# A change to a kernel

A Trainium2 kernel in raw Bass. Each change is traced through the code before it is run; then its result is given, and at the end why.

## The inputs

From the reference program:

~~~python
kernel_name = 'mk_seq_preln_d4_jaxref_r8_83fd7d'
~~~

The reference program's inputs, by name, type and shape:

~~~text
L0_attn_x: float32 [1, 2048, 128]
L0_attn_qkv_w: float32 [128, 384]
L0_attn_qkv_b: float32 [384]
L0_attn_rq_w: float32 [128, 32]
L0_attn_rq_b: float32 [32]
L0_attn_rkv_w: float32 [128, 64]
L0_attn_rkv_b: float32 [64]
L0_attn_rout_w: float32 [32, 128]
L0_attn_rout_b: float32 [128]
L0_attn_out_w: float32 [128, 128]
L0_attn_out_b: float32 [128]
L0_attn_gl_w: float32 [8, 1]
L0_attn_gr_w: float32 [8, 1]
L0_ffn_w_gate: float32 [352, 128]
L0_ffn_w_up: float32 [352, 128]
L0_ffn_w_down: float32 [128, 352]
L1_attn_Wq: float32 [128, 128]
L1_attn_Wk: float32 [128, 128]
L1_attn_Wv: float32 [128, 128]
L1_ffn_rw1: float32 [128, 128]
L1_ffn_rb1: float32 [128]
L1_ffn_rw2: float32 [128, 8]
L1_ffn_rb2: float32 [8]
L1_ffn_we1: float32 [8, 128, 512]
L1_ffn_be1: float32 [8, 512]
L1_ffn_we2: float32 [8, 512, 128]
L1_ffn_be2: float32 [8, 128]
L2_attn_Wq: float32 [128, 128]
L2_attn_Wk: float32 [128, 128]
L2_attn_Wv: float32 [128, 128]
L2_attn_Wo: float32 [128, 128]
L2_attn_q_scale: float32 [16]
L2_attn_k_scale: float32 [16]
L2_ffn_wqkv: float32 [2, 128, 1536]
L2_ffn_q_scale: float32 [2, 64]
L2_ffn_k_scale: float32 [2, 64]
L2_ffn_wo: float32 [2, 512, 128]
L2_ffn_ln_g: float32 [2, 128]
L2_ffn_ln_b: float32 [2, 128]
L2_ffn_w1: float32 [2, 128, 682]
L2_ffn_b1: float32 [2, 682]
L2_ffn_w2: float32 [2, 341, 128]
L2_ffn_b2: float32 [2, 128]
L3_attn_in_proj_w: float32 [772, 128]
L3_attn_conv_w: float32 [512, 4]
L3_attn_conv_b: float32 [512]
L3_attn_dt_bias: float32 [4]
L3_attn_A_log: float32 [4]
L3_attn_D: float32 [4]
L3_attn_norm_w: float32 [256]
L3_attn_out_proj_w: float32 [128, 256]
L3_attn_dec_w: float32 [3, 128]
L3_attn_dec_b: float32 [3]
L3_ffn_router_weight: float32 [128, 16]
L3_ffn_gate_up_proj: float32 [16, 128, 128]
L3_ffn_gate_up_proj_bias: float32 [16, 128]
L3_ffn_down_proj: float32 [16, 64, 128]
L3_ffn_down_proj_bias: float32 [16, 128]
~~~

## The kernel

This version passes the check below. Parts that the changes do not touch are left out, as marked.

~~~python
from contextlib import ExitStack
import numpy as np
import concourse.bass as bass
from concourse import mybir
F32 = mybir.dt.float32
BF16 = mybir.dt.bfloat16
ALU = mybir.AluOpType
ACT = mybir.ActivationFunctionType
AX = mybir.AxisListType
P = 128
S = 2048
NT = S // P
CH = 512
NC = S // CH
H = 16
HD = P // H
# ... lines 17 to 20 left out
QK_ROWS = TERMS * HD
QKM_ROWS = QK_ROWS + 3
# ... lines 23 to 25 left out
    def sb(self, name, shape, dt=F32):
        return self.ctx.enter_context(self.nc.sbuf_tensor(f"{self.name}_{name}", shape, dt))
    def ps(self, name, cols=CH, dt=F32):
        return self.ctx.enter_context(self.nc.psum_tensor(f"{self.name}_{name}", [P, cols], dt))
    def sem(self, name):
        s = self.nc.alloc_semaphore(name=f"{self.name}_{name}")
        self.sems.append(s)
        return s
# ... lines 34 to 61 left out
def build_constants(nc, g):
    st = Stage(nc, "const")
    made = st.sem("made")
    count = [0]
    with st.block() as block:
        @block.gpsimd
        def _(pool):
# ... lines 69 to 72 left out
            def fill(t, v):
                chain(nc.gpsimd.memset(t, v))
            def keep(t, op, base, cm, step, value, n=P):
                chain(nc.gpsimd.affine_select(out=t, in_=t, compare_op=op, fill=value, base=base,
                                              pattern=[[step, n]], channel_multiplier=cm))
# ... lines 78 to 83 left out
            chain(nc.gpsimd.affine_select(out=g.spread[:].rearrange("p s (h d) -> p s h d", d=HD),
                                          in_=g.spread[:].rearrange("p s (h d) -> p s h d", d=HD),
                                          compare_op=ALU.not_equal, fill=1.0, base=0,
                                          pattern=[[-1, P // H], [-(P // H), H], [0, HD]], channel_multiplier=1))
            fill(g.blockdiag[:], 1.0)
            v = g.blockdiag[:].rearrange("p (h d) -> p h d", d=HD)
            for base, cm, step in ((0, 1, -HD), (HD - 1, -1, HD)):
                chain(nc.gpsimd.affine_select(out=v, in_=v, compare_op=ALU.is_ge, fill=0.0, base=base,
                                              pattern=[[step, H], [0, HD]], channel_multiplier=cm))
# ... lines 93 to 104 left out
    st = Stage(nc, "loadx")
# ... lines 106 to 113 left out
    st = Stage(nc, "storex")
# ... lines 115 to 121 left out
def layernorm_transpose(nc, g, name, keep_rows=None, normalise=True, src=None, shifted=False):
    st = Stage(nc, name)
    X = g.X if src is None else src
# ... lines 125 to 134 left out
    with st.block() as block:
# ... lines 136 to 142 left out
        def rows(dve):
# ... lines 144 to 190 left out
def query_block(kind, at):
    return at % 4 * 4 + at // 4 if kind == "causal" else at
def attention_plan(kind):
    def keys(at):
        qb = query_block(kind, at)
# ... lines 196 to 201 left out
def attention_core(nc, g, name, kind, scale, ahead, pair_at):
    a_plan, b_plan = attention_plan(kind)
    NA, NB = len(a_plan), len(b_plan)
    LEAD = max(2, round(NA * ahead))
    LEAD = max(2, round(NA * ahead))
    st = Stage(nc, name)
    qh = [st.sb(f"qh{i}", [P, S], BF16) for i in range(4)]
    kh = [st.sb(f"kh{i}", [P, S], BF16) for i in range(4)]
    vh = [st.sb(f"vh{i}", [P, NT, 32]) for i in range(2)]
    prob = [st.sb(f"prob{i}", [P, 2 * CH]) for i in range(4)]
    oh = [st.sb(f"oh{i}", [P, CH]) for i in range(4)]
    npart = 5
    mpart = st.sb("mpart", [P, NT, npart])
# ... lines 215 to 219 left out
    psA = [st.ps(f"psA{i}") for i in range(3)]
    psB = [st.ps(f"psB{i}", 2 * CH) for i in range(2)]
    psV = st.ps("psV")
# ... lines 223 to 226 left out
    a_scored = st.sem("a_scored")
# ... lines 228 to 232 left out
    b_scored = st.sem("b_scored")
    b_exped = st.sem("b_exped")
    pv_done = st.sem("pv_done")
    o_copied = st.sem("o_copied")
    o_stored = [st.sem(f"o_stored{i}") for i in range(4)]
    def mask_of(kb, place, by_query):
        qb = query_block(kind, place)
# ... lines 240 to 246 left out
    part = {}
    seen = [0] * NT
    for n, pieces in enumerate(a_plan):
        for qb, kb, nb, at in pieces:
# ... lines 251 to 254 left out
    for u, pieces in enumerate(b_plan):
        for kb, qb, nb, at in pieces:
            last_of_chunk[qb // 4] = (u, at)
    first_of_chunk = {}
    for u, pieces in reversed(list(enumerate(b_plan))):
        for kb, qb, nb, at in reversed(pieces):
            first_of_chunk[qb // 4] = (u, at)
    with st.block() as block:
# ... lines 263 to 307 left out
        def _(pool):
            for b in range(4):
                nc.gpsimd.memset(kh[b][:], 1.0).then_inc(preset, 1)
            for p in range(2):
                nc.gpsimd.memset(vh[p][:], 0.0).then_inc(preset, 1)
            pool.wait_ge(preset, 6)
            for p in range(2):
                nc.gpsimd.memset(vh[p][:, :, HD:HD + 1], 1.0).then_inc(preset, 1)
            nc.gpsimd.memset(mpart[:], -3.0e38).then_inc(preset, 1)
            nc.gpsimd.memset(mb[:], 0.0).then_inc(preset, 1)
            def lay_v(h):
                wait(pool, pv_done, (h - 1).count(NB))
                nc.gpsimd.tensor_copy(vh[h.k % 2][:, :, 0:HD], g.V[:, :, bass.ds(h.count(HD), HD)]).then_inc(vh_ready, 1)
# ... lines 321 to 327 left out
        def _(pe):
            def a_unit(h, n):
# ... lines 330 to 333 left out
                wait(pe, a_reduced, h.count(NA, held_since(n, 3, NA)))
                for qb, kb, nb, at in a_plan[n]:
                    ins = nc.tensor.matmul(psA[n % 3][:, at * P:(at + nb) * P], qh[b][0:QK_ROWS, qb * P:(qb + 1) * P],
                                           kh[b][0:QK_ROWS, kb * P:(kb + nb) * P], start=True,
                                           stop=not any(mask_of(kb + i, qb, True) for i in range(nb)),
                                           skip_group_check=True)
# ... lines 340 to 344 left out
                ins.then_inc(a_scored, 1)
            def transpose_m(h):
                wait(pe, m_step, (h + 1).count(6))
                nc.tensor.transpose(psM, mb[:].rearrange("p a b -> p (a b)"), g.identb[:]).then_inc(mT_written, 1)
            def b_unit(h, u):
# ... lines 350 to 352 left out
                wait(pe, b_exped, h.count(NB, held_since(u, 2, NB)))
                for kb, qb, nb, at in b_plan[u]:
                    ins = nc.tensor.matmul(psB[u % 2][:, at * P:(at + nb) * P], kh[b][0:QKM_ROWS, kb * P:(kb + 1) * P],
                                           qh[b][0:QKM_ROWS, qb * P:(qb + nb) * P], start=True,
                                           stop=not any(mask_of(kb, qb + i, False) for i in range(nb)),
                                           skip_group_check=True)
# ... lines 359 to 363 left out
                ins.then_inc(b_scored, 1)
            def pv(h, u):
                p = h.k % 2
                if u == 0:
                    wait(pe, vh_ready, (h + 1).count(1))
                    wait(pe, o_copied, h.count(1))
                wait(pe, b_exped, h.count(NB, u + 1))
# ... lines 371 to 375 left out
                ins.then_inc(pv_done, 1)
            tail = range((NB - 1) // 2 * 2, NB)
            def step(h, first=False, next_two=2):
                a_units = [(1, n) for n in range(LEAD, NA)] if next_two >= 1 else []
                turn_at = len(a_units)
                a_units += [(2, n) for n in range(LEAD)] if next_two == 2 else []
                total, done, active = max(NA, len(a_units)), 0, 0
                turn_unit = 0 if turn_at == 0 and next_two else None
                def more_maxima():
                    nonlocal done, active
                    active += 1
                    quota = total * active // (2 * NB - 2 * (turn_at > 0))
                    while done < min(quota, len(a_units)):
                        if done == turn_at and turn_unit is None:
                            return
                        a_unit(h + a_units[done][0], a_units[done][1])
                        done += 1
                for u in range(NB):
# ... lines 394 to 396 left out
                    if u == 1 and not first:
                        for v in tail:
                            pv(h - 1, v)
                    if pair_at == "odd" and u % 2 and u > 1:
                        pv(h, u - 3)
                        pv(h, u - 2)
                    elif u % 2 == 0 and u and (pair_at == "even" or u == NB - 1):
# ... lines 404 to 409 left out
                    if turn_unit is None and done >= turn_at and next_two:
                        turn_unit = u + 1
                while done < len(a_units):
                    a_unit(h + a_units[done][0], a_units[done][1])
                    done += 1
            pe.wait_ge(preset, 10)
            for n in range(NA):
                a_unit(Head(0), n)
            transpose_m(Head(0))
            for n in range(LEAD):
                a_unit(Head(1), n)
            step(Head(0), first=True)
# ... lines 422 to 430 left out
        def _(act):
            def copy_o(h):
                b = h.k % 4
                wait(act, pv_done, (h + 1).count(NB))
                wait(act, o_stored[b], h.turn(128))
                nc.scalar.activation(oh[b][:], psV[:], ACT.Copy).then_inc(o_copied, 1)
            def step(h, first=False):
                for u in range(NB):
                    wait(act, b_scored, h.count(NB, u + 1))
                    wait(act, pv_done, h.count(NB, held_since(u, 4, NB)))
                    n = sum(x[2] for x in b_plan[u]) * P
                    nc.scalar.activation(prob[u % 4][:, 0:n], psB[u % 2][:, 0:n], ACT.Exp, scale=scale).then_inc(b_exped, 1)
                    if u == 1 and not first:
                        copy_o(h - 1)
            step(Head(0), first=True)
# ... lines 446 to 454 left out
        def _(dve):
            def maxima(h):
                for n in range(NA):
                    wait(dve, a_scored, h.count(NA, n + 1))
                    for qb, kb, nb, at in a_plan[n]:
                        k = part[n, at]
                        ins = nc.vector.tensor_reduce(mpart[:, qb, k:k + 1], psA[n % 3][:, at * P:(at + nb) * P],
                                                      AX.X, ALU.max)
                    ins.then_inc(a_reduced, 1)
                wait(dve, a_reduced, (h + 1).count(NA))
# ... lines 465 to 469 left out
                chain(nc.vector.tensor_reduce(mrow[:], mpart[:], AX.X, ALU.max))
# ... lines 471 to 474 left out
                chain(nc.vector.tensor_copy(mb[:, 1, :], mrest[:]))
                chain(nc.vector.tensor_tensor(mb[:, 2, :], mrest[:], mb[:, 1, :], ALU.subtract))
                wait(dve, mT_written, (h + 1).count(1))
                wait(dve, m_loaded, h.count(48))
                nc.vector.tensor_copy(mT[:], psM[0:3 * NT, :]).then_inc(mT_ready, 1)
            dve.wait_ge(preset, 10)
            maxima(Head(0))
# ... lines 482 to 494 stand in the diff
    mrow, mrest = st.sb("mrow", [P, NT]), st.sb("mrest", [P, NT])
    mb = st.sb("mb", [P, P // NT, NT], BF16)
    mT = [st.sb(f"mT{i}", [3 * NT, P], BF16) for i in range(2)]
# ... lines 498 to 515 stand in the diff
        if h + 1 < H:
            slots += [("scores", h + 1, n) for n in range(GAP, LEAD)]
# ... lines 518 to 531 stand in the diff
                        lo, nj = copy + 3 * HD * i, 3 if i < 2 else 2
                        sp.dma_start(qa[b][lo:lo + nj * HD, :], g.qparts[i:i + 1, heads, :]
                                     .broadcast_to([nj, HD, S])).then_inc(qa_loaded[b], 16)
                    sp.dma_start(ka[b][copy:copy + 6 * HD, :], g.kparts[h:h + 1].broadcast_to([2, 3 * HD, S])).then_inc(qa_loaded[b], 16)
                    sp.dma_start(ka[b][copy + 6 * HD:copy + 8 * HD, :], g.kparts[h, 0:2 * HD]).then_inc(qa_loaded[b], 16)
# ... lines 537 to 543 stand in the diff
                                 .broadcast_to([3, HD, S])).then_inc(qh_loaded[b], 16)
                if h == 0:
                    sp.wait_ge(ones_set, 3)
                sp.dma_start(kh[b][0:QK_ROWS, :], g.kparts[h:h + 1].broadcast_to([3, 3 * HD, S])).then_inc(qh_loaded[b], 16)
            def load_m(h):
                sp.wait_ge(a_freed, turned_by[h])
                for i in range(3):
                    sp.dma_start(qh[h % 3][QK_ROWS + i:QK_ROWS + i + 1, :].rearrange("o (t j) -> o t j", j=P),
                                 mT[h % 2][i * NT:(i + 1) * NT, :]).then_inc(m_loaded[h % 2], 16)
            def store_o(h):
                b = h % 2
                sp.wait_ge(o_copied, h + 1)
# ... lines 556 to 577 left out
        def _(pool):
            tt, copy = nc.gpsimd.tensor_tensor, nc.gpsimd.tensor_copy
            steps = [0]
            def lay_v(h):
                if h >= 2:
                    pool.wait_ge(pv_done, NT * (h - 1))
                copy(vh[h % 2][:, :, 0:HD], g.V[:, :, h * HD:(h + 1) * HD]).then_inc(vh_ready, 1)
            def chain(ins):
                ins.then_inc(split_step, 1)
                steps[0] += 1
                pool.wait_ge(split_step, steps[0])
            def split_maxima(h):
                pool.wait_ge(negm_ready, h + 1)
                if h:
                    pool.wait_ge(a_scored, turned_by[h - 1])
                m = negm[h % 2]
                chain(copy(mb[:, 0, :], m[:]))
# ... lines 595 to 600 stand in the diff
            pool.wait_ge(v_zeroed, 2)
            for p in range(2):
                nc.gpsimd.memset(vh[p][:, :, HD:HD + 1], 1.0).then_inc(v_ones_set, 1)
            pool.wait_ge(v_ones_set, 2)
# ... lines 605 to 614 stand in the diff
            def fill_slot(i):
                what, h, n = slots[i]
                ps = psA[i % 2]
                if i >= 2:
                    pe.wait_ge(a_freed, i - 1)
                if what == "maxima":
                    pe.wait_ge(split_step, 4 * (h + 1))
                    nc.tensor.transpose(ps[:].bitcast(BF16)[:, 0:P], mb[:].rearrange("p a b -> p (a b)"),
                                        g.identb[:]).then_inc(a_scored, 1)
# ... lines 624 to 676 stand in the diff
                b = h % 2
                act.wait_ge(pv_done, NT * (h + 1))
                if h >= 2:
# ... lines 680 to 698 stand in the diff
                    if h >= 2:
                        dve.wait_ge(m_loaded[h % 2], 48 * (h // 2))
                    nc.vector.tensor_copy(mT[h % 2][:], psA[i % 2][:].bitcast(BF16)[0:3 * NT, 0:P]).then_inc(a_freed, 1)
# ... lines 702 to 709 stand in the diff
                    if h >= 2:
                        dve.wait_ge(split_step, 4 * (h - 1))
                    nc.vector.tensor_scalar(negm[h % 2][:], mrow[:], -1.0, -M_FLOOR, ALU.mult, ALU.min).then_inc(negm_ready, 1)
    st.close()
def attention_front(nc, g, name, wqT, wkT, wvT, bq=None, bk=None, bv=None, func=None, head_scales=None, spread_queries=False):
    st = Stage(nc, name)
    func = func or ACT.Identity
    w = st.sb("w", [P, 3, P])
# ... lines 718 to 720 left out
    parts = [[st.sb(f"part{n}{i}", [P, S], BF16) for i in range(3)] for n in ("q", "k")]
# ... lines 722 to 727 left out
    zeroed = st.sem("zeroed")
# ... lines 729 to 738 left out
    def split(dve):
        for half in range(2):
# ... lines 741 to 744 left out
            cols = slice(half * S // 2, (half + 1) * S // 2)
            for step in range(4):
                for which in range(2):
                    sem, f, r = part_step[which], qk[which][:, cols], rest[which][:, cols]
                    p1, p2, p3 = (x[:, cols] for x in parts[which])
                    if step:
                        dve.wait_ge(sem, 4 * half + step)
                    if step == 0:
                        ins = nc.vector.tensor_copy(p1, f)
                    elif step == 1:
                        ins = nc.vector.tensor_tensor(r, f, p1, ALU.subtract)
                    elif step == 2:
# ... lines 757 to 760 left out
    with st.block() as block:
        @block.sync
        def _(sp):
            for i, a in enumerate((wqT, wkT, wvT)):
# ... lines 765 to 772 left out
            for half in range(2):
                cols = slice(half * S // 2, (half + 1) * S // 2)
                for i, after in enumerate((1, 3, 4)):
                    for which in range(2):
                        sp.wait_ge(part_step[which], 4 * half + after)
                        dst = g.qparts[i][:, cols] if which == 0 else g.kparts[:, i * HD:(i + 1) * HD, cols]
                        sp.dma_start(dst, parts[which][i][:, cols]).then_inc(stored, 16)
            sp.wait_ge(stored, 16 * 12)
        @block.tensor
        def _(pe):
# ... lines 783 to 793 left out
            for t in range(NT):
                if t % 4 == 0:
                    pe.wait_ge(qk_ready, t // 4 + 5)
                nc.tensor.matmul(psQ[t // 4][:, t % 4 * P:(t % 4 + 1) * P], g.XnT[:, t * P:(t + 1) * P], w[:, 2, :],
                                 start=True, stop=True, skip_group_check=True).then_inc(v_projected, 1)
            if head_scales:
                pe.wait_ge(gathered, 5)
                for which in range(2):
                    pe.wait_ge(squared, 2 * NC - 1 + which)
                    for i in range(P // H):
                        ins = nc.tensor.matmul(psN[:, which * SEG:(which + 1) * SEG], gather[:, i, :],
                                               rest[which][:, i * SEG:(i + 1) * SEG], start=i == 0,
                                               stop=i == P // H - 1, skip_group_check=True)
# ... lines 807 to 819 left out
        def _(act):
            act.wait_ge(w_loaded, 16 * nload)
            act.wait_ge(zeroed, 1)
# ... lines 823 to 839 left out
        def _(dve):
            if not has_bias:
                nc.vector.memset(bqk[:], 0.0).then_inc(zeroed, 1)
            else:
                dve.wait_ge(w_loaded, 16 * nload)
                nc.vector.tensor_copy(bqk[:], bqk[:]).then_inc(zeroed, 1)
# ... lines 846 to 861 left out
        def _(pool):
            if head_scales:
                v = gather[:].rearrange("p s (h t) -> p s h t", h=H)
                nc.gpsimd.memset(gather[:], 1.0).then_inc(gathered, 1)
                for n, (base, cm, pattern) in enumerate((
# ... lines 867 to 869 left out
                    nc.gpsimd.affine_select(out=v, in_=v, compare_op=ALU.is_ge, fill=0.0, base=base,
                                            pattern=pattern, channel_multiplier=cm).then_inc(gathered, 1)
# ... lines 872 to 877 left out
    st = Stage(nc, name)
# ... lines 879 to 908 left out
def project_add(nc, g, name, srcT, wT, bias_row=None, spread_queries=False):
    st = Stage(nc, name)
# ... lines 911 to 915 left out
    with st.block() as block:
# ... lines 917 to 923 left out
        def _(pe):
            if nload:
                pe.wait_ge(loaded, 16 * nload)
            for t in range(NT):
# ... lines 928 to 930 left out
                else:
                    at = t % 4 * 4 + t // 4 if spread_queries else t
                    ins = nc.tensor.matmul(o, srcT[:, at * P:(at + 1) * P], w[:], start=True, stop=True,
                                           skip_group_check=True)
                ins.then_inc(projected, 1)
        @block.vector
        def _(dve):
            if bias_row is not None:
                dve.wait_ge(loaded, 16 * nload)
                nc.vector.tensor_tensor(g.X[:], g.X[:], b[:].unsqueeze(1).broadcast_to([P, NT, P]), ALU.add).then_inc(bias_added, 1)
# ... lines 941 to 946 left out
NLAT = 64
LH = 4
LD = LH * HD
LCH = S // NLAT
def latent_mix(nc, g, a):
    st = Stage(nc, "latent")
# ... lines 953 to 971 left out
    psA = [st.ps(f"psA{i}") for i in range(4)]
    psB = [st.ps(f"psB{i}") for i in range(4)]
# ... lines 974 to 977 left out
    diag_ready, scored, masked, soft = st.sem("diag_ready"), st.sem("scored"), st.sem("masked"), st.sem("soft_step")
# ... lines 979 to 983 left out
    with st.block() as block:
# ... lines 985 to 994 left out
        def _(pool):
# ... lines 996 to 998 left out
            nc.gpsimd.affine_select(out=lmask[:], in_=lmask[:], compare_op=ALU.is_ge, fill=NEG, base=(NLAT - 1) * LCH,
                                    pattern=[[-LCH, 2 * NLAT]], channel_multiplier=1).then_inc(masks, 1)
# ... lines 1001 to 1006 left out
        def _(dve):
# ... lines 1008 to 1021 left out
            tt(rvs[:], psA[1][:, 0:LD], rv_b[:], ALU.add).then_inc(diag_ready, 1)
# ... lines 1023 to 1025 left out
            for t in range(NT):
                dve.wait_ge(scored, t + 1)
                nc.vector.scalar_tensor_tensor(
# ... lines 1029 to 1031 left out
                    op0=ALU.mult, op1=ALU.add).then_inc(masked, 1)
            dve.wait_ge(masked, NT)
# ... lines 1034 to 1036 left out
            nc.vector.tensor_reduce(mx[:], s3, AX.X, ALU.max).then_inc(soft, 1)
# ... lines 1038 to 1042 left out
            nc.vector.tensor_reduce(den[:], s3, AX.X, ALU.add).then_inc(soft, 1)
# ... lines 1044 to 1057 left out
        def _(act):
            act.wait_ge(loaded, 16 * 9)
            act.wait_ge(kv_projected, 1)
            nc.scalar.activation(rkT[:], psA[0][0:LD, 0:NLAT], ACT.Identity, bias=rk_b[:]).then_inc(kv_ready, 1)
            for c in range(NC):
                act.wait_ge(rq_projected, c + 1)
                nc.scalar.activation(rqT[:, c * CH:(c + 1) * CH], psB[c][0:LD, :], ACT.Identity,
                                     bias=rq_b[:]).then_inc(rq_ready, 1)
            act.wait_ge(soft, 3)
            nc.scalar.activation(sc[:], sc[:], ACT.Exp).then_inc(exped, 1)
            for n in range(2 * NC):
                act.wait_ge(transposed, 4 * (n + 1))
                c, half = n // 2, n % 2
                nc.scalar.activation(scT[:, half, c * CH:(c + 1) * CH], psA[n % 4][:], ACT.Copy).then_inc(t_copied, 1)
            for c in range(NC):
                act.wait_ge(lat_done, c + 1)
                nc.scalar.activation(latT[:, c * CH:(c + 1) * CH], psB[c][0:LD, :], ACT.Copy).then_inc(lat_copied, 1)
            for c in range(NC):
                act.wait_ge(rem_done, c + 1)
                nc.scalar.activation(remT[:, c * CH:(c + 1) * CH], psA[c][:], ACT.Identity, bias=rout_b[:]).then_inc(rem_ready, 1)
            for c in range(NC):
                act.wait_ge(gate_done, c + 1)
                nc.scalar.activation(gate[:, c * CH:(c + 1) * CH], psB[c][:], ACT.Sigmoid).then_inc(gate_ready, 1)
        @block.tensor
        def _(pe):
            mm = nc.tensor.matmul
            pe.wait_ge(loaded, 16 * 9)
            pe.wait_ge(pooled_ready, 3)
            mm(psA[0][0:LD, 0:NLAT], rkv_w[:, 0:LD], pooled[:, 0, :], start=True, stop=True).then_inc(kv_projected, 1)
            mm(psA[1][:, 0:LD], pooled[:].rearrange("p a l -> p (a l)"), rkv_w[:, LD:2 * LD], start=True,
               stop=True).then_inc(kv_projected, 1)
            for c in range(NC):
                mm(psB[c][0:LD, :], rq_w[:], g.XnT[:, c * CH:(c + 1) * CH], start=True, stop=True).then_inc(rq_projected, 1)
            pe.wait_ge(diag_ready, 4)
            pe.wait_ge(rq_ready, NC)
            for t in range(NT):
                if t >= 4:
                    pe.wait_ge(masked, t - 3)
                mm(psB[t % 4][:, 0:LH * NLAT], rqT[:, t * P:(t + 1) * P], rkd[:].rearrange("p h l -> p (h l)"),
# ... lines 1097 to 1099 left out
            for n in range(2 * NC):
# ... lines 1101 to 1103 left out
                for i in range(4):
                    src = sc[:, 4 * c + i, 2 * half:2 * half + 2, :].rearrange("p h l -> p (h l)")
                    nc.tensor.transpose(psA[n % 4][:, i * P:(i + 1) * P], src, g.ident[:]).then_inc(transposed, 1)
            for c in range(NC):
                pe.wait_ge(t_copied, 2 * c + 2)
                for half in range(2):
                    ins = mm(psB[c][0:LD, :], rvd[:, half, :], scT[:, half, c * CH:(c + 1) * CH],
# ... lines 1111 to 1113 left out
            for c in range(NC):
                pe.wait_ge(lat_copied, c + 1)
                mm(psA[c][:], rout_w[:], latT[:, c * CH:(c + 1) * CH], start=True, stop=True).then_inc(rem_done, 1)
            pe.wait_ge(gmat_ready, 2)
            pe.wait_ge(lat_copied, NC)
            for c in range(NC):
                pe.wait_ge(rem_ready, c + 1)
                mm(psB[c][:], gmat[:, 0, :], g.CT[:, c * CH:(c + 1) * CH], start=True, stop=False)
                mm(psB[c][:], gmat[:, 1, :], remT[:, c * CH:(c + 1) * CH], start=False, stop=True).then_inc(gate_done, 1)
# ... lines 1123 to 1127 left out
def l0_attn(nc, g, a):
    layernorm_transpose(nc, g, "l0a_ln")
    w, b = a["L0_attn_qkv_w"], a["L0_attn_qkv_b"]
    attention_front(nc, g, "l0a_front", w[:, 0:P], w[:, P:2 * P], w[:, 2 * P:3 * P],
                    col(b[0:P]), col(b[P:2 * P]), bcast_row(b[2 * P:3 * P]))
    attention_core(nc, g, "l0a_core", "window", float(1.0 / np.sqrt(HD)), 0.5, "even")
    attention_normalise(nc, g, "l0a_norm")
    latent_mix(nc, g, a)
    project_add(nc, g, "l0a_out", g.CT, a["L0_attn_out_w"], bias_row=bcast_row(a["L0_attn_out_b"]))
# ... lines 1137 to 1143 stand in the diff
    layernorm_transpose(nc, g, "l2a_ln")
# ... lines 1145 to 1151 stand in the diff
    st = Stage(nc, name)
    rw_s, rb_s = st.sb("rw", [P, E]), st.sb("rb", [P, E])
    w1, b1 = st.sb("w1", [P, P]), st.sb("b1", [P, 1])
    hT = st.sb("hT", [P, S])
    L = st.sb("L", [P, NT, E])
    gt, eq = st.sb("gt", [P, NT, E, E]), st.sb("eq", [P, NT, E, E])
    tri = st.sb("tri", [P, E, E])
    rank, mx, den = st.sb("rank", [P, NT, E]), st.sb("mx", [P, NT]), st.sb("den", [P, NT])
# ... lines 1160 to 1165 left out
    if rb is not None:
        loads.append((rb_s[:], rb))
# ... lines 1168 to 1170 left out
    with st.block() as block:
# ... lines 1172 to 1176 left out
        def _(pool):
            nc.gpsimd.memset(tri[:], 1.0).then_inc(tri_built, 1)
            pool.wait_ge(tri_built, 1)
            nc.gpsimd.affine_select(out=tri[:], in_=tri[:], compare_op=ALU.is_gt, fill=0.0, base=0,
                                    pattern=[[1, E], [-1, E]], channel_multiplier=0).then_inc(tri_built, 1)
        @block.tensor
        def _(pe):
# ... lines 1184 to 1188 left out
            for t in range(NT):
                if hidden is not None:
                    pe.wait_ge(hid_ready, t // 4 + 1)
                nc.tensor.matmul(psL[:, t * E:(t + 1) * E], src[:, t * P:(t + 1) * P], rw_s[:], start=True, stop=True,
                                 skip_group_check=True).then_inc(scored, 1)
# ... lines 1194 to 1199 left out
        def _(act):
# ... lines 1201 to 1206 left out
            nc.scalar.activation(L[:], L[:], ACT.Exp).then_inc(exped, 1)
# ... lines 1208 to 1211 left out
        def _(dve):
# ... lines 1213 to 1232 left out
            chain(nc.vector.tensor_reduce(rank[:], gt[:], AX.X, ALU.add))
            chain(nc.vector.tensor_reduce(mx[:], L[:], AX.X, ALU.max))
# ... lines 1235 to 1238 left out
            chain(nc.vector.tensor_reduce(den[:], g.W[:, :, 0:E], AX.X, ALU.add))
# ... lines 1240 to 1242 left out
def l1_experts(nc, g, a):
    E, HID = 8, 512
    J = HID // P
    st = Stage(nc, "l1e")
# ... lines 1247 to 1322 left out
def l1_ffn(nc, g, a):
# ... lines 1324 to 1327 left out
    with keep.block() as block:
        @block.vector
        def _(dve):
            nc.vector.tensor_tensor(g.X[:], g.X[:], xn[:], ALU.add).then_inc(added, 1)
# ... lines 1332 to 1335 left out
def l3_experts(nc, g, a):
    E, I = 16, 64
    PR = E // 2
    ALPHA, LIMIT = 1.702, 7.0
    st = Stage(nc, "l3e")
# ... lines 1341 to 1354 left out
    units = [(c, r) for c in range(NC) for r in range(PR)]
    with st.block() as block:
# ... lines 1357 to 1366 left out
        def _(pool):
# ... lines 1368 to 1370 left out
            nc.gpsimd.affine_select(out=v, in_=v, compare_op=ALU.is_ge, fill=0.0, base=0,
                                    pattern=[[1, PR * P]], channel_multiplier=-I).then_inc(sel_built, 1)
            pool.wait_ge(sel_built, 2)
            nc.gpsimd.affine_select(out=v, in_=v, compare_op=ALU.is_ge, fill=0.0, base=I - 1,
                                    pattern=[[-1, PR * P]], channel_multiplier=I).then_inc(sel_built, 1)
# ... lines 1376 to 1383 left out
        def _(pe):
            mm = nc.tensor.matmul
# ... lines 1386 to 1394 left out
            def scores(n):
# ... lines 1396 to 1460 left out
QB = 16
FF = 352
FB = FF // QB
# ... lines 1464 to 1468 left out
        self.scale, self.inv = st.sb(name + "scale", [P, blocks]), st.sb(name + "inv", [P, blocks])
# ... lines 1470 to 1501 left out
def l0_ffn(nc, g, a):
# ... lines 1503 to 1508 left out
    st = Stage(nc, "l0w")
    nb = 6 * (P // QB) + FB
# ... lines 1511 to 1514 left out
    zeroed, loaded, transposed, copied = st.sem("zeroed"), st.sem("loaded"), st.sem("transposed"), st.sem("copied")
# ... lines 1516 to 1567 left out
    st = Stage(nc, "l0h")
# ... lines 1569 to 1659 left out
def l3_attn(nc, g, a):
# ... lines 1661 to 1670 left out
    st = Stage(nc, "l3p")
# ... lines 1672 to 1681 left out
        st.sem(n) for n in ("loaded", "u_zeroed", "ch_done", "u_ready", "z_done", "z_ready", "conv_step", "conv_ready",
                            "dt_done", "sp_step", "sp_act", "sums_done", "built")]
    with st.block() as block:
# ... lines 1685 to 1692 left out
        def _(pool):
# ... lines 1694 to 1697 left out
            nc.gpsimd.affine_select(out=incl[:], in_=incl[:], compare_op=ALU.is_ge, fill=0.0, base=0,
                                    pattern=[[1, P]], channel_multiplier=-1).then_inc(built, 1)
            nc.gpsimd.affine_select(out=strict[:], in_=strict[:], compare_op=ALU.is_gt, fill=0.0, base=0,
                                    pattern=[[-1, P]], channel_multiplier=1).then_inc(built, 1)
# ... lines 1702 to 1792 left out
    st = Stage(nc, "l3c")
    R = [st.sb(f"R{i}", [P, NH, P]) for i in range(2)]
    E = [st.sb(f"E{i}", [P, NH, P]) for i in range(2)]
    cbm = [st.sb(f"cbm{i}", [P, P]) for i in range(2)]
    rows = [st.sb(f"rows{i}", [P, 3 * P]) for i in range(2)]
# ... lines 1798 to 1806 left out
    psB = [st.ps(f"psB{i}") for i in range(2)]
# ... lines 1808 to 1811 left out
        st.sem(n) for n in ("loaded", "r_ready", "pre_done", "seg_done", "cbm_ready", "rows_ready", "e_ready", "m_ready",
                            "x_ready", "y_done", "s_done", "s_step", "y_step")]
    YS = 5
    with st.block() as block:
# ... lines 1816 to 1836 left out
        def _(pe):
            mm = nc.tensor.matmul
# ... lines 1839 to 1852 left out
            def post(c):
# ... lines 1854 to 1862 left out
                for h in range(NH):
                    mm(psY[b][:, h * HP:(h + 1) * HP], E[b][:, h, :], xdt[b][:, h, :], start=True, stop=True,
                       skip_group_check=True)
# ... lines 1866 to 1940 left out
        st2.sem(n) for n in ("scaled", "squared", "rms_step", "t_done", "t_ready", "o_done", "o_added")]
# ... lines 1942 to 1988 left out
BH, BD = 8, 64
BI = BH * BD
BW = 64
# ... lines 1992 to 1999 left out
    base = ((half + np.float32(0.4 * BD)) / np.float32(1.4 * BD)).astype(np.float32)
    power = ((t - S // 2) / np.float32(BW // 2)).astype(np.float32)
    scale = np.concatenate([(base[None, :] ** power[:, None]).astype(np.float32)] * 2, -1)
# ... lines 2003 to 2007 left out
    st = Stage(nc, name)
    lo = P // 2
# ... lines 2010 to 2018 left out
    psV = [st.ps(f"psV{i}") for i in range(2)]
    loaded, avg_built, turned, lower_out, upper_out, mean_done, centred, squared, var_done, std_ready, rstd_ready, y_ready, out_ready = [
        st.sem(n) for n in ("loaded", "avg_built", "turned", "lower_out", "upper_out", "mean_done", "centred", "squared", "var_done",
                            "std_ready", "rstd_ready", "y_ready", "out_ready")]
# ... lines 2023 to 2134 left out
    st = Stage(nc, name)
# ... lines 2136 to 2147 left out
        st.sem(n) for n in ("projected", "v_ready", "squared", "norm2_ready", "norm_ready", "norm_step", "same_ready",
                            "swap_ready", "q_added", "k_added", "k_scaled")]
# ... lines 2150 to 2272 left out
def local_attention(nc, g, name, wo_dram, qT, kT, V, rn, R):
    st = Stage(nc, name)
    NJ = BH // 2
# ... lines 2276 to 2281 left out
    prob = [g.CT[:, 0:2 * CH], g.CT[:, 2 * CH:4 * CH], st.sb("prob", [P, 2 * CH])]
# ... lines 2283 to 2289 left out
        st.sem(n) for n in ("loaded", "built", "rq_ready", "scored", "max_ready", "nmx_ready", "exped", "den_ready", "p_scaled",
                            "p_turned", "p_ready")]
    back_ready, pv_done, o_ready, w_done, added = [st.sem(n) for n in ("back_ready", "pv_done", "o_ready", "w_done", "added")]
# ... lines 2293 to 2333 left out
            def score(t):
                ps = psS[t % 2]
                if t >= 2:
                    pe.wait_ge(exped, BH * (t - 1))
                for e in range(2):
                    mm(ps[:, e * CH:(e + 1) * CH], g.identb[:], mask[min(t, 1)][:].rearrange("p j n -> p (j n)"),
                       start=True, stop=False, skip_group_check=True)
                for j in range(NJ):
                    for w in range(2):
                        first = BW if t + w == 0 else 0
                        for e in range(2):
                            rows = slice(BW * e, BW * e + BW)
                            lo = t * P + BW * w
                            ins = mm(ps[BW * w:BW * w + BW, e * CH + j * P + first:e * CH + (j + 1) * P],
                                     qT[rows, j, lo:lo + BW], kT[rows, j, lo - BW + first:lo + BW],
                                     start=False, stop=True, skip_group_check=True)
                ins.then_inc(scored, 1)
# ... lines 2351 to 2450 left out
    st = Stage(nc, name)
# ... lines 2452 to 2455 left out
    psA = [st.ps(f"psA{i}") for i in range(2)]
# ... lines 2457 to 2460 left out
    units = [(c, k) for c in range(NC) for k in range(3)]
# ... lines 2462 to 2555 left out
    def sb(name, shape, dt=F32):
        return ctx.enter_context(nc.sbuf_tensor(name, shape, dt))
    g.X = sb("X", [P, NT, P])
# ... lines 2559 to 2561 left out
    g.ident, g.identb, g.ones, g.blockdiag = sb("ident", [P, P]), sb("identb", [P, P], BF16), sb("ones", [P, P]), sb("blockdiag", [P, P])
# ... lines 2563 to 2566 left out
    g.caus_q, g.caus_k = sb("caus_q", [P, P], BF16), sb("caus_k", [P, P], BF16)
# ... lines 2568 to 2599 left out
~~~

## The check

Each version is built for the chip and then run in the instruction-level simulator with its race detector on. The run must end, and the outputs must be finite and agree with the reference within bounds. A version can fail by a data race, a semaphore race, a deadlock, NaN or inf, wrong values, a read of memory that it has not written, or a refusal by the build. The simulator fills memory that was never written with NaN and refuses most reads of bytes that still belong to an earlier tile.

## Change 1, to the kernel above

~~~diff
--- before.py
+++ after.py
@@ -482,13 +482,55 @@
             for i in range(H - 1):
                 maxima(Head(1, i, 1))
     st.close()
-def wide_attention_core(nc, g, name, scale):
+def maxima_plan(kind):
+    rows = []
+    for place in range(NT):
+        nk = query_block(kind, place) + 1 if kind == "causal" else NT
+        rows.append([(place, kb, min(4, nk - kb)) for kb in range(0, nk, 4)])
+    pairs, single = [], []
+    for chunks in rows:
+        pairs += [chunks[i:i + 2] for i in range(0, len(chunks) - 1, 2)]
+        if len(chunks) % 2:
+            single.append(chunks[-1])
+    single.sort(key=lambda x: x[0] % 4)
+    pairs += [single[i:i + 2] for i in range(0, len(single), 2)]
+    seen, units = [0] * NT, []
+    for pair in pairs:
+        products = [(e, 4 * e, place, kb, nb) for e, (place, kb, nb) in enumerate(pair)]
+        (p0, k0, n0), (p1, k1, n1) = pair
+        runs = [(p0, 0, 4 + n1)] if p0 == p1 else [(p0, 0, n0), (p1, 4, 4 + n1)]
+        maxima = []
+        for place, lo, hi in runs:
+            maxima.append((place, seen[place], lo, hi))
+            seen[place] += 1
+        masked = [at + nb - 1 for e, at, place, kb, nb in products
+                  if kind == "causal" and kb + nb - 1 == query_block(kind, place)]
+        units.append((products, maxima, masked))
+    assert max(seen) <= 2
+    return units
+def exponentials_plan(kind):
+    units, used = [[]], 0
+    for kb in range(NT):
+        for c in range(NC):
+            first = max(0, -(-(kb - c) // 4)) if kind == "causal" else 0
+            nb = 4 - first
+            if nb <= 0:
+                continue
+            if used + nb > 4:
+                units.append([])
+                used = 0
+            units[-1].append((used, kb, 4 * c + first, nb))
+            used += nb
+    return units
+def attention_core2(nc, g, name, kind, scale):
     st = Stage(nc, name)
-    NU, PER_KB, LEAD, GAP = 2 * NT, NC, 8, 4
+    a_units, b_units = maxima_plan(kind), exponentials_plan(kind)
+    NA, NB, RING = len(a_units), len(b_units), 8
+    LEAD, GAP = NA // 4, NA // 8
     qa, ka = [[st.sb(f"{n}{i}", [P, S], BF16) for i in range(2)] for n in ("qa", "ka")]
     qh, kh = [[st.sb(f"{n}{i}", [P, S], BF16) for i in range(3)] for n in ("qh", "kh")]
     vh = [st.sb(f"vh{i}", [P, NT, 32]) for i in range(2)]
-    prob = [st.sb(f"prob{i}", [P, CH]) for i in range(2 * PER_KB)]
+    prob = [st.sb(f"prob{i}", [P, CH]) for i in range(RING)]
     oh = [st.sb(f"oh{i}", [P, CH]) for i in range(2)]
     mpart = st.sb("mpart", [P, NT, 2])
     negm = [st.sb(f"negm{i}", [P, NT]) for i in range(2)]
@@ -498,18 +540,20 @@
     psA = [st.ps(f"psA{i}", 2 * CH) for i in range(2)]
     psB = [st.ps(f"psB{i}") for i in range(3)]
     psV = st.ps("psV")
-    ones_set, v_zeroed, v_ones_set, mb_zeroed = st.sem("ones_set"), st.sem("v_zeroed"), st.sem("v_ones_set"), st.sem("mb_zeroed")
+    ones_set, v_zeroed, v_ones_set, mb_zeroed, low_set = [
+        st.sem(n) for n in ("ones_set", "v_zeroed", "v_ones_set", "mb_zeroed", "low_set")]
     qa_loaded = [st.sem(f"qa_loaded{i}") for i in range(2)]
     qh_loaded = [st.sem(f"qh_loaded{i}") for i in range(3)]
     vh_ready, a_scored, a_freed, mrow_ready, negm_ready = (
         st.sem("vh_ready"), st.sem("a_scored"), st.sem("a_freed"), st.sem("mrow_ready"), st.sem("negm_ready"))
     split_step, m_loaded = st.sem("split_step"), [st.sem(f"m_loaded{i}") for i in range(2)]
-    b_scored, b_exped, pv_done, o_copied = st.sem("b_scored"), st.sem("b_exped"), st.sem("pv_done"), st.sem("o_copied")
+    b_scored, b_exped, zeroed, pv_done, o_copied = [
+        st.sem(n) for n in ("b_scored", "b_exped", "zeroed", "pv_done", "o_copied")]
     o_stored = [st.sem(f"o_stored{i}") for i in range(2)]
     slots = [("scores", 0, n) for n in range(LEAD)]
     group_end = []
     for h in range(H):
-        slots += [("scores", h, n) for n in range(LEAD, NU)]
+        slots += [("scores", h, n) for n in range(LEAD, NA)]
         if h + 1 < H:
             slots += [("scores", h + 1, n) for n in range(GAP)]
         slots.append(("maxima", h, 0))
@@ -518,14 +562,25 @@
         group_end.append(len(slots))
     scored_by = {(h, n): i + 1 for i, (what, h, n) in enumerate(slots) if what == "scores"}
     turned_by = {h: i + 1 for i, (what, h, n) in enumerate(slots) if what == "maxima"}
-    PER_HEAD = NT * PER_KB
+    last_unit = {kb: u for u, pieces in enumerate(b_units) for at, kb, place, nb in pieces}
+    last_row = {u: max(kb for at, kb, place, nb in pieces) for u, pieces in enumerate(b_units)}
+    LATE = 3
+    per_step = group_end[1] - group_end[0]
+    split_at = next(u for u in range(NB) if per_step * (u + 1) // NB >= NA - LEAD)
+    diagonal = {}
+    for u, pieces in enumerate(b_units):
+        for at, kb, place, nb in pieces:
+            if kind == "causal" and query_block(kind, place) == kb:
+                diagonal[u] = diagonal.get(u, []) + [at]
+    ND = sum(len(x) for x in diagonal.values())
+    zeroed_by = {u: sum(len(x) for v, x in diagonal.items() if v <= u) for u in range(NB)}
     with st.block() as block:
         @block.sync
         def _(sp):
             def load_a(h):
                 b = h % 2
                 if h >= 2:
-                    sp.wait_ge(a_scored, scored_by[h - 2, NU - 1])
+                    sp.wait_ge(a_scored, scored_by[h - 2, NA - 1])
                 heads = slice(h * HD, (h + 1) * HD)
                 for copy in (0, 64):
                     for i in range(3):
@@ -537,7 +592,7 @@
             def load_b(h):
                 b = h % 3
                 if h >= 3:
-                    sp.wait_ge(b_scored, PER_HEAD * (h - 2))
+                    sp.wait_ge(b_scored, NB * (h - 2))
                 heads = slice(h * HD, (h + 1) * HD)
                 for i in range(3):
                     sp.dma_start(qh[b][3 * HD * i:3 * HD * (i + 1), :], g.qparts[i:i + 1, heads, :]
@@ -595,6 +650,12 @@
                 chain(tt(mrest[:], m[:], mb[:, 0, :], ALU.subtract))
                 chain(copy(mb[:, 1, :], mrest[:]))
                 chain(tt(mb[:, 2, :], mrest[:], mb[:, 1, :], ALU.subtract))
+            def zero_future(h, u):
+                pool.wait_ge(b_exped, NB * h + u + 1)
+                for at in diagonal[u]:
+                    p = prob[(NB * h + u) % RING][:, at * P:(at + 1) * P]
+                    nc.gpsimd.affine_select(out=p, in_=p, compare_op=ALU.is_ge, fill=0.0, base=0, pattern=[[1, P]],
+                                            channel_multiplier=-1).then_inc(zeroed, 1)
             nc.gpsimd.memset(mb[:], 0.0).then_inc(mb_zeroed, 1)
             for p in range(2):
                 nc.gpsimd.memset(vh[p][:], 0.0).then_inc(v_zeroed, 1)
@@ -605,10 +666,15 @@
             pool.wait_ge(mb_zeroed, 1)
             lay_v(0)
             lay_v(1)
+            split_maxima(0)
             for h in range(H):
-                split_maxima(h)
-                if 2 <= h + 1 < H:
-                    lay_v(h + 1)
+                for u in range(NB):
+                    if u in diagonal:
+                        zero_future(h, u)
+                    if u == NB // 4 and 2 <= h + 1 < H:
+                        lay_v(h + 1)
+                    if u == split_at and h + 1 < H:
+                        split_maxima(h + 1)
         @block.tensor
         def _(pe):
             mm = nc.tensor.matmul
@@ -624,53 +690,61 @@
                     return
                 if n == 0:
                     pe.wait_ge(qa_loaded[h % 2], 160 * (h // 2 + 1))
-                qb, lo = n // 2, n % 2 * 2 * CH
-                for e in range(2):
+                products, maxima, masked = a_units[n]
+                for e, at, place, kb, nb in products:
                     rows = slice(64 * e, 64 * e + 64)
-                    ins = mm(ps[:, e * CH:(e + 1) * CH], qa[h % 2][rows, qb * P:(qb + 1) * P],
-                             ka[h % 2][rows, lo + e * CH:lo + (e + 1) * CH], start=True, stop=True)
+                    ins = mm(ps[:, at * P:(at + nb) * P], qa[h % 2][rows, place * P:(place + 1) * P],
+                             ka[h % 2][rows, kb * P:(kb + nb) * P], start=True, stop=at + nb - 1 not in masked,
+                             skip_group_check=True)
+                for at in masked:
+                    ins = mm(ps[:, at * P:(at + 1) * P], g.identb[:], g.caus_q[:], start=False, stop=True,
+                             skip_group_check=True)
                 ins.then_inc(a_scored, 1)
-            def score(h, kb, c):
-                u = PER_HEAD * h + PER_KB * kb + c
-                if kb + c == 0:
+            def score(h, u):
+                n = NB * h + u
+                if u == 0:
                     pe.wait_ge(qh_loaded[h % 3], 64 * (h // 3 + 1))
                     pe.wait_ge(m_loaded[h % 2], 48 * (h // 2 + 1))
-                if u >= 3:
-                    pe.wait_ge(b_exped, u - 2)
-                mm(psB[u % 3][:], kh[h % 3][0:QKM_ROWS, kb * P:(kb + 1) * P], qh[h % 3][0:QKM_ROWS, c * CH:(c + 1) * CH],
-                   start=True, stop=True).then_inc(b_scored, 1)
+                if n >= 3:
+                    pe.wait_ge(b_exped, n - 2)
+                for at, kb, place, nb in b_units[u]:
+                    ins = mm(psB[n % 3][:, at * P:(at + nb) * P], kh[h % 3][0:QKM_ROWS, kb * P:(kb + 1) * P],
+                             qh[h % 3][0:QKM_ROWS, place * P:(place + nb) * P], start=True, stop=True, skip_group_check=True)
+                ins.then_inc(b_scored, 1)
             def values(h, kb):
-                u = PER_HEAD * h + PER_KB * kb
-                pe.wait_ge(b_exped, u + PER_KB)
+                pe.wait_ge(b_exped, NB * h + last_unit[kb] + 1)
+                if ND:
+                    pe.wait_ge(zeroed, ND * h + zeroed_by[last_unit[kb]])
                 if kb == 0:
                     pe.wait_ge(vh_ready, h + 1)
                     if h:
                         pe.wait_ge(o_copied, h)
-                for c in range(NC):
-                    ins = mm(psV[32 * c:32 * c + 32, :], vh[h % 2][:, kb, :], prob[(u + c) % (2 * PER_KB)][:],
-                             start=kb == 0, stop=kb == NT - 1, skip_group_check=True)
+                for u, pieces in enumerate(b_units):
+                    for at, row, place, nb in pieces:
+                        if row == kb:
+                            c, lo = place // 4, place % 4 * P
+                            ins = mm(psV[32 * c:32 * c + 32, lo:lo + nb * P], vh[h % 2][:, kb, :],
+                                     prob[(NB * h + u) % RING][:, at * P:(at + nb) * P], start=kb == 0,
+                                     stop=kb == (12 + c if kind == "causal" else NT - 1), skip_group_check=True)
                 ins.then_inc(pv_done, 1)
             pe.wait_ge(mb_zeroed, 1)
-            done = 0
+            done, row = 0, 0
             while done < group_end[0]:
                 fill_slot(done)
                 done += 1
             for h in range(H):
-                todo = (group_end[h + 1] if h + 1 < H else done) - done
-                first = done
-                for kb in range(NT):
-                    score(h, kb, 0)
-                    score(h, kb, 1)
-                    while done < first + todo * (kb + 1) // NT:
+                first, todo = done, (group_end[h + 1] if h + 1 < H else done) - done
+                for u in range(NB):
+                    score(h, u)
+                    while row < NT * H and NB * (row // NT) + last_unit[row % NT] + LATE <= NB * h + u:
+                        values(row // NT, row % NT)
+                        row += 1
+                    while done < first + todo * (u + 1) // NB:
                         fill_slot(done)
                         done += 1
-                    score(h, kb, 2)
-                    score(h, kb, 3)
-                    if kb:
-                        values(h, kb - 1)
-                    elif h:
-                        values(h - 1, NT - 1)
-            values(H - 1, NT - 1)
+            while row < NT * H:
+                values(row // NT, row % NT)
+                row += 1
         @block.scalar
         def _(act):
             def copy_o(h):
@@ -680,19 +754,23 @@
                     act.wait_ge(o_stored[b], 128 * (h // 2))
                 nc.scalar.activation(oh[b][:], psV[:], ACT.Copy).then_inc(o_copied, 1)
             for h in range(H):
-                for n in range(PER_HEAD):
-                    u = PER_HEAD * h + n
-                    act.wait_ge(b_scored, u + 1)
-                    if u >= 2 * PER_KB:
-                        act.wait_ge(pv_done, u // PER_KB - 1)
-                    nc.scalar.activation(prob[u % (2 * PER_KB)][:], psB[u % 3][:], ACT.Exp, scale=scale).then_inc(b_exped, 1)
-                    if n == 5 and h:
+                for u in range(NB):
+                    n = NB * h + u
+                    act.wait_ge(b_scored, n + 1)
+                    if n >= RING:
+                        old_h, old_u = divmod(n - RING, NB)
+                        act.wait_ge(pv_done, NT * old_h + last_row[old_u] + 1)
+                    cols = sum(nb for at, kb, place, nb in b_units[u]) * P
+                    nc.scalar.activation(prob[n % RING][:, 0:cols], psB[n % 3][:, 0:cols], ACT.Exp, scale=scale).then_inc(b_exped, 1)
+                    if u == LATE + 1 and h:
                         copy_o(h - 1)
             copy_o(H - 1)
         @block.vector
         def _(dve):
             for b in range(3):
                 nc.vector.memset(kh[b][:], 1.0).then_inc(ones_set, 1)
+            nc.vector.memset(mpart[:], -3.0e38).then_inc(low_set, 1)
+            dve.wait_ge(low_set, 1)
             for i, (what, h, n) in enumerate(slots):
                 dve.wait_ge(a_scored, i + 1)
                 if what == "maxima":
@@ -702,8 +780,11 @@
                     continue
                 if n == 0 and h:
                     dve.wait_ge(mrow_ready, h)
-                nc.vector.tensor_reduce(mpart[:, n // 2, n % 2:n % 2 + 1], psA[i % 2][:], AX.X, ALU.max).then_inc(a_freed, 1)
-                if n == NU - 1:
+                products, maxima, masked = a_units[n]
+                for place, part, lo, hi in maxima:
+                    ins = nc.vector.tensor_reduce(mpart[:, place, part:part + 1], psA[i % 2][:, lo * P:hi * P], AX.X, ALU.max)
+                ins.then_inc(a_freed, 1)
+                if n == NA - 1:
                     dve.wait_ge(a_freed, i + 1)
                     nc.vector.tensor_reduce(mrow[:], mpart[:], AX.X, ALU.max).then_inc(mrow_ready, 1)
                     dve.wait_ge(mrow_ready, h + 1)
@@ -1137,7 +1218,7 @@
 def l1_attn(nc, g, a):
     layernorm_transpose(nc, g, "l1a_ln")
     attention_front(nc, g, "l1a_front", a["L1_attn_WqT"], a["L1_attn_WkT"], a["L1_attn_WvT"])
-    wide_attention_core(nc, g, "l1a_core", float(1.0 / np.sqrt(np.float32(P))))
+    attention_core2(nc, g, "l1a_core", "full", float(1.0 / np.sqrt(np.float32(P))))
     attention_normalise(nc, g, "l1a_norm")
     project_add(nc, g, "l1a_out", g.CT, None)
 def l2_attn(nc, g, a):
@@ -1145,7 +1226,7 @@
     scales = [a[n].unsqueeze(1).unsqueeze(2).broadcast_to([H, HD, 1]) for n in ("L2_attn_q_scale", "L2_attn_k_scale")]
     attention_front(nc, g, "l2a_front", a["L2_attn_WqT"], a["L2_attn_WkT"], a["L2_attn_WvT"],
                     func=ACT.Silu, head_scales=scales, spread_queries=True)
-    attention_core(nc, g, "l2a_core", "causal", 1.0, 0.8, "odd")
+    attention_core2(nc, g, "l2a_core", "causal", 1.0)
     attention_normalise(nc, g, "l2a_norm")
     project_add(nc, g, "l2a_out", g.CT, a["L2_attn_WoT"], spread_queries=True)
 def router(nc, g, name, E, rw, rb=None, hidden=None):
~~~

### Trace

1. Inventory, in diff order.
 - `maxima_plan` and `exponentials_plan` are new.
 - `attention_core2` replaces `wide_attention_core`, with `prob` a ring of 8 and LEAD and GAP derived from NA.
 - New semaphores are `low_set` and `zeroed`; new tables are `last_unit`, `last_row`, `diagonal`, `zeroed_by` and `split_at`.
 - `load_a` and `load_b` waits use NA and NB.
 - Pool gains `zero_future` and a per-unit loop.
 - PE: `fill_slot`, `score`, `values` and the main loop are rewritten.
 - ACT has a new ring wait and `copy_o` at u == 4.
 - DVE gains the `mpart` memset and plan-driven reductions.
 - l1 and l2 now call the new core.

2. Full plan. Each place has chunks 0, 4, 8, 12, so two pairs per place: NA = 32, LEAD = 8, GAP = 4, as before. Each run is (place, 0, 8), 1024 columns. In `exponentials_plan` nb = 4 always, giving NB = 64. `diagonal` is empty and ND = 0, so PE skips the `zeroed` wait.

3. Causal maxima plan. Place 4c+j holds query block 4j+c, so it has j+1 chunks, the last of length c+1. Pairs: j=1 gives 4, j=2 gives 4, j=3 gives 8. Singles: 8 (j=0 and j=2), sorted into 4 pairs. NA = 20, LEAD = 5, GAP = 2. Does a same-place run (0, 4+n1) read unwritten PSUM columns? Its first chunk is never the short last one, so n0 = 4. Different places use two runs that stop at their own lengths. `seen` reaches at most 2. For j=0 and j=1 part 1 is never reduced into, but `memset(mpart[:], -3.0e38)` with `wait_ge(low_set, 1)` precedes, so the row maximum is sound.

4. Mask in psA. Products e=0 and e=1 start at columns 0 and 512, one bank each. Each bank gets one `start=True`, then, where its product ends on the diagonal, `start=False` with `identb` and `caus_q` on its last block, whose bits were just set. Does the second product clear the first's bits? The Trainium skill's PSUM page limits the clear to one 2 KiB bank, and they differ. The two 64-row products never share a bank; the mask uses all rows, and matmuls complete in program order.

5. Causal exponentials. nb per (kb, c) is 4 - ceil((kb-c)/4), clamped. Greedy packing gives kb0 u0-3, kb1 u4-7, kb2 u8-11, kb3 u12-15, kb4 u16-19, kb5 u20-23, kb6 u24-26, kb7 u27-29, kb8 u30-31, kb9 u32-33, kb10 u34-35, kb11 u35-36, kb12 u36-37, kb13 u37-38, kb14 u38, kb15 u39. NB = 40. Several `start=True` matmuls in one psB bank clear only bits, and none accumulates. ACT reads `0:cols`, exactly the packed width.

6. `zero_future`. Partition is key, column is query; `base=0, pattern=[[1, P]], channel_multiplier=-1` keeps query >= key. Only the first block of a piece with c == kb % 4 is diagonal; one per kb, ND = 16. `at` is that piece's start. Pool touches SBUF only. Could unmasked future scores overflow in Exp? They are reduced by the masked maximum, and q/k pass through `head_scales`; the lines that apply these and the value of `M_FLOOR` are left out, so overflow is not shown.

7. `values`. At kb=0 all four chunks have nb = 4, one piece each, so `start=True` covers all 512 columns of its quadrant. Later rows add onto columns whose bits are set. `stop` at 12+c is each chunk's last row. PE waits `b_exped` and `zeroed` through `last_unit[kb]`: for kb=11, u36, both containing units are covered. Pool and PE cannot touch the same prob block out of order.

8. Ring reuse. Exp n=12 overwrites unit 4 and waits for row 1 (`last_row[4]+1` = 2). Row 1 ends at u7 and is issued after score 10, which needs b_exped 8. Exp 43 (head 1, u3) overwrites u35 and waits pv_done 12; row 11 ends at u36, issued at u39. In general the row needed by exp n ends by n-5, so it is issued by score n-2. No cycle. Pool's writes precede through `zeroed` then `pv_done`.

9. Pool pacing. per_step = 21; 21(u+1)//40 >= 15 first at u=28 in causal. Pool zeroes through u28, then `split_maxima(h+1)` waits for negm. PE fills those 15 slots at u28 after values with last unit <= 25, all zeroed already. The maxima slot is the 18th, at u=34, and waits for the split. Values of row 7 (u29) come at u32, when the pool can have passed the split. `a_scored` at `turned_by[h]` was reached a head earlier, so mb is not overwritten early. Could this close a loop? negm waits only `split_step` of two heads before, so no. Full: split_at = 46.

10. `lay_v(h+1)` at u = 10 (16 in full) waits pv_done 16h. The last row of head h-1 is issued at u=2 of head h. For h=1, full: `lay_v(2)` waits 16, reached early in head 1, ahead of split(2). Its use is at head 2.

11. `copy_o(h-1)` after exp u=4 waits pv_done 16h, issued at u=2. Values(h, 0) come at u=6 and wait `o_copied` h. psV is neither overwritten early nor stuck.

12. Loads. `load_b` waits `NB * (h - 2)`, all of head h-3; `load_a` waits `scored_by[h-2, NA-1]`. The SP order lies in left-out, unchanged lines; the waits keep the same meaning. Query columns are in place order, matching `spread_queries=True` and project_add's `at`.

13. Reductions: only the last per unit increments `a_freed`, on VectorE, whose queue is strict FIFO; the mrow reduction waits `a_freed` i+1. The next head's unit 0 waits `mrow_ready`.

14. Space: PSUM 4+3+1 = 8 banks, as before. SBUF for l2: 40 KiB of qa/ka/qh/kh, 4 of vh, 16 of prob, 4 of oh, the size that l1 already held. Two extra semaphores over `wide_attention_core` are minor.

15. Weighing. No fault found. The riskiest new access is Pool's in-place zeroing of a prob slot beside PE reads and ACT reuse; `pe.wait_ge(zeroed, ND * h + zeroed_by[last_unit[kb]])` together with the ring's `pv_done` wait closes it. The residual risk is a numeric one from unmasked exponentials and left-out lines. The forecast is a pass.

Verdict before the run: it passes the check (chance of passing: 84 in 100).

### Result

The version deadlocked.

~~~text
DeadlockException: Deadlock detected!
simulate(): machine quiescent with 46 timeline(s) still parked — deadlock:
  core 0 I-18339: parked on SemWait { wait: SyncWait { sync_type: semaphore, id: 113, ant_name: Some("l2a_core_a_freed"), wait_mode: sem_ge_imm, wait_value: Some(336), wait_reg: None }, receive_overhead_ns: 0 }
  core 0 I-19000: parked on SemWait { wait: SyncWait { sync_type: semaphore, id: 115, ant_name: Some("l2a_core_negm_ready"), wait_mode: sem_ge_imm, wait_value: Some(16), wait_reg: None }, receive_overhead_ns: 8 }
  core 0 I-23123: parked on SemWait { wait: SyncWait { sync_type: semaphore, id: 121, ant_name: Some("l2a_core_zeroed"), wait_mode: sem_ge_imm, wait_value: Some(232), wait_reg: None }, receive_overhead_ns: 29 }
  core 0 I-25220: parked on SemWait { wait: SyncWait {
~~~

## Trying a fix

The printed waits are in `l2a_core`; the message is cut inside the fourth. PE's `zeroed` 232 = 16*14 + 8 is `values(14, 7)`. Pool's `negm_ready` 16 is `split_maxima(15)`, and 336 is `load_m(15)` on SP. `split_at` comes from `per_step = group_end[1] - group_end[0]` = 21, giving u = 28. Step 14 has no following lead, so it fills only 16 slots, and `16 * (u + 1) // 40` reaches 15 at u = 37. Pool therefore parks after u28, with row 7's diagonal block in u29 not zeroed; PE issues row 7 at u32, before head 15's last maxima. The faulty line is the single `split_at`. Pool needs each step's own turning unit. Moving the split alone keeps PE's schedule; the full plan takes the same formula.

~~~diff
--- before.py
+++ after.py
@@ -566,6 +566,6 @@
     last_row = {u: max(kb for at, kb, place, nb in pieces) for u, pieces in enumerate(b_units)}
     LATE = 3
-    per_step = group_end[1] - group_end[0]
-    split_at = next(u for u in range(NB) if per_step * (u + 1) // NB >= NA - LEAD)
+    split_at = [next(u for u in range(NB) if (group_end[h + 1] - group_end[h]) * (u + 1) // NB >= NA - LEAD)
+                for h in range(H - 1)]
     diagonal = {}
     for u, pieces in enumerate(b_units):
@@ -674,5 +674,5 @@
                     if u == NB // 4 and 2 <= h + 1 < H:
                         lay_v(h + 1)
-                    if u == split_at and h + 1 < H:
+                    if h + 1 < H and u == split_at[h]:
                         split_maxima(h + 1)
         @block.tensor
~~~

Steps 0 to 13 keep u = 28. In step 14 Pool zeroes through u37 before it waits. PE then needs at most row 9 before filling the fifteenth slot, so DVE can finish `negm`. At u39 row 11 ends at u36, already zeroed, and the maxima slot finds the split coming. The full plan's step 14 moves to u61, where `ND` is 0. No count or space changes. What remains is a value error or race later in the run that the deadlock hid. Chance of passing: 90 in 100.

The patched version passed the check.

The passing run confirms that the per-step `split_at` ends the deadlock and that no second fault lay behind it in this check; the patched version was not run on a chip. The patch cures the fault and gives up no part of the change. The full plan's new threshold, u = 61, was not tested alone. PE's pacing by `todo` is another place to mend. The deadlock message is cut inside its fourth wait, whose semaphore is not printed; only the three waits before it are shown to be in `l2a_core`.

## Why change 1 failed

An in-order engine may block on another's result only where that engine can reach it without work still behind the block. The rule comes from the code's own semaphore arithmetic. In `wide_attention_core`, `values` had no wait on Pool's zeroing, so a Pool parked in `split_maxima` for the next head held back no row of the current head. These waits are unsatisfiable on a chip too, which the Trainium skill's "Debugging Trainium Hangs" lists as a cause of hangs (not run).

The trace in hindsight. Step 9 went wrong. It computed "per_step = 21; 21(u+1)//40 >= 15 first at u=28" and then let PE fill "those 15 slots at u28" for every head. That is Pool's threshold. PE's own pace was `first + todo * (u + 1) // NB`, and `todo` was assumed equal to `per_step` without trying the last trip that prefetches.

The printed `if h + 1 < H:` guards on the prefetch slots were the sign that one group is shorter. The step had already noted that row 7 comes at u=32, "when the pool can have passed the split"; in head 14 it cannot.

Its closing question, "Could this close a loop?", was answered only from the `split_step` wait on `negm`, not from the scores that `negm` needs. Step 15's "No fault found" rests on this. The patched version takes the threshold from each step's own slot count.

To carry over. When one engine's blocking point is placed by a steady-state count and another engine paces its work by a per-trip count, compute both for the last trip that still has work, where the group is shorter.
